# A change to a kernel

A Trainium2 kernel in raw Bass. Each change is traced through the code before it is run; then its result is given, and at the end why.

## The inputs

From the reference program:

~~~python
kernel_name = 'mk_adaln_d1_jaxref_r4_a360af'
_drawn_inputs = setup_inputs
def setup_inputs(seed: int=0):
    np.random.seed(seed)
    _w = jnp.asarray
    def _L0_attn_setup():
        import jax, jax.numpy as jnp
        import numpy as np
        EPS = 1e-15
        HEAD_DIM = 32
        PAD_VAL = 1.0
        key = jax.random.key(seed)
        k1, k2, k3, k4 = jax.random.split(key, 4)
        B, N, C = (2, 1024, 512)
        s = 1.0 / np.sqrt(C).astype(np.float32)
        x = jax.random.normal(k1, (B, N, C), jnp.float32)
        w_qkv = jax.random.normal(k2, (3 * C, C), jnp.float32) * s
        w_proj = jax.random.normal(k3, (C, C), jnp.float32) * s
        b_proj = jax.random.normal(k4, (C,), jnp.float32) * 0.01
        return {'x': x, 'w_qkv': w_qkv, 'w_proj': w_proj, 'b_proj': b_proj}
    _L0_attn_in = _L0_attn_setup()
    def _L0_ffn_setup():
        import jax, jax.numpy as jnp
        import numpy as np
        E = 8
        K = 2
        DIM = 512
        INTER = 352
        N_SHARED = 2
        STD = 0.02
        key = jax.random.key(seed)
        ks = jax.random.split(key, 9)
        B, S = (2, 512)
        return {'x': jax.random.normal(ks[0], (B, S, DIM), dtype=jnp.float32), 'gate_w': jax.random.normal(ks[1], (E, DIM), dtype=jnp.float32) * STD, 'router_bias': jnp.zeros((E,), dtype=jnp.float32), 'W1': jax.random.normal(ks[2], (E, DIM, INTER), dtype=jnp.float32) * STD, 'W3': jax.random.normal(ks[3], (E, DIM, INTER), dtype=jnp.float32) * STD, 'W2': jax.random.normal(ks[4], (E, INTER, DIM), dtype=jnp.float32) * STD, 'sw1': jax.random.normal(ks[5], (N_SHARED * INTER, DIM), dtype=jnp.float32) * STD, 'sw3': jax.random.normal(ks[6], (N_SHARED * INTER, DIM), dtype=jnp.float32) * STD, 'sw2': jax.random.normal(ks[7], (DIM, N_SHARED * INTER), dtype=jnp.float32) * STD}
    _L0_ffn_in = _L0_ffn_setup()
    _L0_c = _w((lambda *s: np.random.randn(*s).astype(np.float32) * 0.05)(4, 512))
    _L0_wmod = _w((lambda *s: np.random.randn(*s).astype(np.float32) * 0.05)(512, 6 * 512) * 512 ** (-0.5))
    _d = {'L0_attn_x': _L0_attn_in['x'], 'L0_attn_w_qkv': _L0_attn_in['w_qkv'], 'L0_attn_w_proj': _L0_attn_in['w_proj'], 'L0_attn_b_proj': _L0_attn_in['b_proj'], 'L0_ffn_gate_w': _L0_ffn_in['gate_w'], 'L0_ffn_router_bias': _L0_ffn_in['router_bias'], 'L0_ffn_W1': _L0_ffn_in['W1'], 'L0_ffn_W3': _L0_ffn_in['W3'], 'L0_ffn_W2': _L0_ffn_in['W2'], 'L0_ffn_sw1': _L0_ffn_in['sw1'], 'L0_ffn_sw3': _L0_ffn_in['sw3'], 'L0_ffn_sw2': _L0_ffn_in['sw2'], 'L0_c': _L0_c, 'L0_wmod': _L0_wmod}
    _x0 = _d['L0_attn_x']
    _d['L0_attn_x'] = jax.random.normal(jax.random.fold_in(jax.random.key(seed), 1), (4, 1024, 512), dtype=_x0.dtype)
    del _x0
    return _d
def setup_inputs(seed=0):
    import zlib
    import numpy as np
    out = dict(_drawn_inputs(seed))
    spreads = {'L0_ffn_router_bias': (0.0, 0.8)}
    factors = {'L0_attn_w_qkv': 5.444,
     'L0_attn_w_proj': 5.11,
     'L0_attn_b_proj': 8.0,
     'L0_ffn_gate_w': 8.0,
     'L0_ffn_W1': 7.974,
     'L0_ffn_W3': 7.808,
     'L0_ffn_W2': 7.806,
     'L0_ffn_sw1': 4.003,
     'L0_ffn_sw3': 3.918,
     'L0_ffn_sw2': 3.91,
     'L0_c': 2.848,
     'L0_wmod': 2.84}
    for name, (base, spread) in spreads.items():
        noise = np.random.default_rng([zlib.crc32(name.encode()), seed]).standard_normal(out[name].shape)
        drawn = base * np.exp(spread * noise) if base else spread * noise
        out[name] = jnp.asarray(drawn.astype(out[name].dtype))
    for name, factor in factors.items():
        out[name] = (out[name] * factor).astype(out[name].dtype)
    return out
~~~

## The kernel

This version passes the check below. Parts that the changes do not touch are left out, as marked.

~~~python
from contextlib import ExitStack
import concourse.bass as bass
from concourse import mybir
F32 = mybir.dt.float32
F16 = mybir.dt.float16
I32 = mybir.dt.int32
U32 = mybir.dt.uint32
ALU = mybir.AluOpType
ACT = mybir.ActivationFunctionType
AX = mybir.AxisListType
P = 128
B, N, C = 4, 1024, 512
HEAD = 32
T = B * N
TILES = T // P
BT = N // P
KC = C // P
E, TOP = 8, 2
INTER = 352
SHARED = 704
SH_TILES = 6
SH_HALF = SHARED - 5 * P
SLOT_TILES = (T * TOP + E * (P - 1)) // P
SLOTS = SLOT_TILES * P
SCALE = 64.0
# ... lines 26 to 39 left out
def setup(nc, m):
    with ExitStack() as ctx:
        sb = lambda name, shape, dt: ctx.enter_context(nc.sbuf_tensor(name, shape, dt))
# ... lines 43 to 45 left out
        stage = sb("stage", [P, 2, 3 * C], F32)
# ... lines 47 to 50 left out
        zero = sb("zero", [P, SLOT_TILES], I32)
        ps = [ctx.enter_context(nc.psum_tensor(f"ps_mod{j}", [B, C], F32)) for j in range(6)]
        sem = m.sem
        c_loaded, silu_done = sem("c_loaded"), sem("silu_done")
        wmod_loaded = [sem(f"wmod_loaded{k}") for k in range(KC)]
        stage_loaded = [sem(f"stage_loaded{k}") for k in range(2)]
# ... lines 57 to 63 stand in the diff
        with nc.Block() as block:
            @block.sync
            def _(sp):
# ... lines 67 to 69 left out
                sp.dma_start(bproj[:, :], m.b_proj.partition_broadcast(B)).then_inc(small_loaded, 16)
                sp.dma_start(gstage[:, :, :], m.gate_t.rearrange("(k p) e -> p k e", p=P)).then_inc(small_loaded, 16)
                for n, (src, _, w) in enumerate(pieces):
                    if n >= 2:
                        sp.wait_ge(stage_hi, n - 1)
                        sp.wait_ge(stage_lo, n - 1)
                    sp.dma_start(stage[:, n % 2, 0:w], src).then_inc(stage_loaded[n % 2], 16)
# ... lines 77 to 90 stand in the diff
                act.activation(sct[:, :, :], ct[:, :, :], ACT.Silu).then_inc(silu_done, 1)
                for n, (_, dst, w) in enumerate(pieces):
                    act.wait_ge(stage_loaded[n % 2], 16 * (n // 2 + 1))
                    act.activation(dst[:, 0, :], stage[:, n % 2, 0:w], ACT.Copy, scale=SCALE).then_inc(stage_hi, 1)
                act.wait_ge(small_loaded, 32)
                act.activation(m.gate[:, :, 0, :], gstage[:, :, :], ACT.Copy, scale=SCALE).then_inc(stage_hi, 1)
            @block.vector
            def _(v):
# ... lines 99 to 106 left out
                steps = 0
                def step(instruction):
                    nonlocal steps
                    steps += 1
                    instruction.then_inc(mod_step, 1)
                    v.wait_ge(mod_step, steps)
# ... lines 113 to 138 left out
            def _(pool):
                steps = 0
                def step(instruction):
                    nonlocal steps
# ... lines 143 to 149 stand in the diff
                step(pool.memset(m.heads[:, :], VK_SCALE))
                step(pool.affine_select(out=m.heads[:, :], in_=m.heads[:, :], compare_op=ALU.is_ge, fill=0.0,
# ... lines 152 to 159 left out
def front(nc, m):
    with ExitStack() as ctx:
        sb = lambda name, shape, dt: ctx.enter_context(nc.sbuf_tensor(name, shape, dt))
        pb = lambda name, shape: ctx.enter_context(nc.psum_tensor(name, shape, F32))
        sem = m.sem
# ... lines 165 to 193 left out
        with nc.Block() as block:
            @block.sync
            def _(sp):
                def load(b, c):
# ... lines 198 to 202 left out
                    sp.dma_start(xb[:, c % 4, :], m.x[bass.ds(i * P, P), :]).then_inc(x_loaded[c % 4], 16)
                def load_piece(b, c):
                    if not there(b, c):
                        return
                    i = 8 * b + c
                    if not (isinstance(b, int) and i < 2):
                        sp.wait_ge(s_lo, i - 1)
                    sp.dma_start(sstage[:, c % 2, :], m.sh_flat[:, bass.ds(i * PIECE, PIECE)]).then_inc(s_loaded[c % 2], 16)
# ... lines 211 to 229 left out
            def _(v):
# ... lines 231 to 287 left out
                def piece_low(b, c):
                    if not there(b, c):
                        return
                    i = 8 * b + c
                    v.wait_ge(s_hi, i + 1)
                    v.scalar_tensor_tensor(out=m.sh[:, 1, bass.ds(i * PIECE, PIECE)], in0=sstage[:, c % 2, :], scalar=SCALE,
                                           in1=m.sh[:, 0, bass.ds(i * PIECE, PIECE)], op0=ALU.mult, op1=ALU.subtract).then_inc(s_lo, 1)
# ... lines 295 to 337 left out
            def _(pe):
# ... lines 339 to 348 left out
                def project(b, c):
# ... lines 350 to 352 left out
                    first = isinstance(b, int) and i == 0
# ... lines 354 to 391 left out
def back(nc, m):
    with ExitStack() as ctx:
        sb = lambda name, shape, dt: ctx.enter_context(nc.sbuf_tensor(name, shape, dt))
        pb = lambda name, shape: ctx.enter_context(nc.psum_tensor(name, shape, F32))
        sem = m.sem
# ... lines 397 to 402 left out
        t1 = sb("t1", [P, C], F32)
# ... lines 404 to 413 left out
        m.rows = sb("rows_b", [P, B, 4, C], F32)
# ... lines 415 to 417 left out
        ot_done, ot_hi, ot_ready, y_done, t1_ready, x2_ready = sem("ot_done"), sem("ot_hi"), sem("ot_ready"), sem("y_done"), sem("t1_ready"), sem("x2_ready")
# ... lines 419 to 430 left out
        def over_tiles(eng, slot, rows=False):
# ... lines 432 to 444 left out
        with nc.Block() as block:
# ... lines 446 to 554 left out
            def _(act):
                def slot(t, c):
                    u, d = t - 1, c - 1
                    if there(u):
# ... lines 559 to 561 left out
                        act.activation(ot[:, d % 2, 0, :, :], ps_ot[:, :, :], ACT.Copy).then_inc(ot_hi, 1)
                    u, d = t - LAG_T, c - LAG_T
                    if there(u):
# ... lines 565 to 568 left out
                        act.activation(h2t[:, d % 2, 0, :, :], ps_ht[:, :, :], ACT.Copy).then_inc(h2t_hi, 1)
                    u, d = t - LAG_L, c - LAG_L
                    if there(u):
                        act.wait_ge(l_done, u + 1)
                        act.activation(m.logits[:, u, :], ps_l[:, :], ACT.Copy, scale=1.0 / SCALE).then_inc(l_ready, 1)
                    u, d = t - LAG_H2, c - LAG_H2
                    if there(u):
                        act.wait_ge(centred2_ready, u + 1)
                        act.wait_ge(rstd2_ready, u + 1)
                        act.activation(centred[:, d % 2, :], centred[:, d % 2, :], ACT.Copy, scale=rstd[:, d % 2, :]).then_inc(scaled_ready, 1)
                over_tiles(act, slot)
            @block.tensor
            def _(pe):
                def slot(t, c):
# ... lines 583 to 606 left out
                    if there(u):
# ... lines 608 to 613 left out
                        mm.then_inc(y_done, 1)
# ... lines 615 to 626 left out
def shared_steps(nc, m, ctx, tag, first):
    sb = lambda name, shape, dt: ctx.enter_context(nc.sbuf_tensor(name + tag, shape, dt))
    sem = lambda name: m.sem(name + tag)
    CH = 2 * P
# ... lines 631 to 645 stand in the diff
    def load_h(sp, n, c):
        if not (isinstance(n, int) and n < 2):
            sp.wait_ge(up_done, J * (n - 1))
# ... lines 649 to 662 stand in the diff
        if not (isinstance(n, int) and i < 2):
            act.wait_ge(at_ready, i - 1)
        if j < J - 1:
# ... lines 666 to 672 stand in the diff
        i = J * n + j
        w = P if j < J - 1 else SH_HALF
        act.wait_ge(act_done, i + 1)
        if j == 0 and not is_first(n):
            act.wait_ge(y_done, 2 * n)
        act.activation(at[0:w, j, 0, :], act_sb[0:w, j % 2, :], ACT.Copy).then_inc(at_hi, 1)
    def multiply(v, n, c, j):
        i = J * n + j
        v.wait_ge(silu_done, i + 1)
        if j < J - 1:
            v.scalar_tensor_tensor(out=act_sb[:, j % 2, :], in0=ps_h[j % 2][:, 1, :], scalar=1.0 / SCALE,
                                   in1=act_sb[:, j % 2, :], op0=ALU.mult, op1=ALU.mult).then_inc(act_done, 1)
        else:
            v.wait_ge(h3c_done, n + 1)
            v.tensor_tensor(act_sb[0:SH_HALF, j % 2, :], h3c[0:SH_HALF, :], act_sb[0:SH_HALF, j % 2, :], ALU.mult).then_inc(act_done, 1)
    def low(v, n, c, j):
        w = P if j < J - 1 else SH_HALF
        v.wait_ge(at_hi, J * n + j + 1)
        v.tensor_tensor(at[0:w, j, 1, :], act_sb[0:w, j % 2, :], at[0:w, j, 0, :], ALU.subtract).then_inc(at_ready, 1)
# ... lines 692 to 704 stand in the diff
            pe.wait_ge(ht_loaded[c % 2], 32 * (n // 2 + 1))
        if not (isinstance(n, int) and i < 2):
            pe.wait_ge(act_done, i - 1)
        parts = 2 if j < J - 1 else 1
# ... lines 709 to 715 left out
    def down(pe, n, c):
        for j0, j1 in ((0, J - 1), (J - 1, J)):
            pe.wait_ge(at_ready, J * n + j1)
            for t in range(2):
                if j0 == 0 and not is_first(n):
                    pe.wait_ge(t1_done, 2 * n - 1 + t)
                for j in range(j0, j1):
                    w = P if j < J - 1 else SH_HALF
                    lo = KC * 2 * SHARED + j * C
                    tok = slice(t * P, (t + 1) * P)
                    mm = split_matmul(nc, ps_y[t][:, :], (at[0:w, j, 0, tok], at[0:w, j, 1, tok]),
# ... lines 727 to 734 stand in the diff
        sb = lambda name, shape, dt: ctx.enter_context(nc.sbuf_tensor(name, shape, dt))
        sem = m.sem
# ... lines 737 to 743 stand in the diff
            flat, used = places[e]
            size = shape[0] * (shape[1] if len(shape) > 1 else 1) * (shape[2] if len(shape) > 2 else 1) * (1 if dt == F16 else 2)
            places[e][1] += size
            assert places[e][1] <= 3 * 2 * C
            piece = flat[0:rows, used:used + size]
            piece = piece if dt == F16 else piece.bitcast(dt)
            names = "abc"[:len(shape)]
            return piece.rearrange(f"p ({' '.join(names)}) -> p {' '.join(names)}", **dict(zip(names, shape)))
        scores = view(E - 1, (TILES, E), F32)
        sel = view(E - 1, (TILES, E), F32)
        top = view(E - 1, (TILES, 8), F32)
        index = view(E - 1, (TILES, 8), U32)
        choice = view(E - 1, (TOP, TILES, E), F32)
        both = view(E - 2, (TILES, E), F16)
# ... lines 758 to 782 stand in the diff
        idx_copied = sem("idx_copied")
        scattered = [sem(f"scattered{j}") for j in range(2)]
# ... lines 785 to 790 stand in the diff
                src = (m.w1_d, m.w3_d)[which][bass.ds(e, 1), k * P:(k + 1) * P, :].rearrange("o p n -> (o p) n")
                return src, m.w13[:, e, k, :, which * INTER:(which + 1) * INTER], P, INTER
            k = q - 2 * KC
            rows = min(P, INTER - k * P)
            src = m.w2_d[bass.ds(e, 1), k * P:k * P + rows, :].rearrange("o p n -> (o p) n")
            return src, m.w2[0:rows, e, k, :, :], rows, C
        def over_chunks(eng, chunk):
            for n in (0, 1):
                chunk(n, n)
            with eng.Fori(1, CHUNKS // 2 - 1) as pair:
                for c in range(2):
                    chunk(2 * pair + c, c)
# ... lines 803 to 809 stand in the diff
                for b in range(2):
                    sp.dma_start(gb[:, b, :], m.mod_d[b, 5 * C:6 * C].partition_broadcast(P)).then_inc(gb_loaded, 16)
                sp.dma_start(bias[:, :], m.router_bias.partition_broadcast(P)).then_inc(gb_loaded, 16)
                s.load_h(sp, 0, 0)
# ... lines 814 to 846 stand in the diff
            def _(v):
                steps = 0
                def step(instruction):
                    nonlocal steps
# ... lines 851 to 857 stand in the diff
                    nonlocal steps
                    for t in range(TILES):
# ... lines 860 to 869 stand in the diff
                        step(v.tensor_tensor(choice[:, k, :, :], expert_no[:, :].unsqueeze(1).to_broadcast([P, TILES, E]),
                                             indexf[:, k, :].unsqueeze(2).to_broadcast([P, TILES, E]), ALU.is_equal))
                        step(v.tensor_tensor(sel[:, :, :], choice[:, k, :, :], scores[:, :, :], ALU.mult))
                        step(v.reduce_sum(m.weight[:, k, :], sel[:, :, :], AX.X))
                    step(v.tensor_tensor(wsum[:, :], m.weight[:, 0, :], m.weight[:, 1, :], ALU.add))
                    step(v.tensor_scalar(wsum[:, :], wsum[:, :], SUM_EPS, None, ALU.max))
                    step(v.reciprocal(wsum[:, :], wsum[:, :]))
                    for k in range(TOP):
                        step(v.tensor_tensor(m.weight[:, k, :], m.weight[:, k, :], wsum[:, :], ALU.mult))
                    v.tensor_tensor(both[:, :, :], choice[:, 0, :, :], choice[:, 1, :, :], ALU.add).then_inc(both_ready, 1)
                def place():
                    v.wait_ge(ranks_done, 2)
                    rank = ps_r[:, 0, :].rearrange("p (t e) -> p t e", e=E)
                    total = ps_r[:, 1, :].rearrange("p (t e) -> p e t", e=E)
                    pos = sel
                    run = top[:, :, :].rearrange("p t e -> p (t e)").rearrange("p (e t) -> p e t", e=E)
                    for e in range(E):
                        step(v.tensor_tensor_scan(run[:, e, :], onesf[:, :], total[:, e, :], 0.0, ALU.mult, ALU.add))
                    step(v.tensor_scalar(padded[:, :], run[:, :, TILES - 1], float(P - 1), None, ALU.add))
                    step(v.tensor_copy(count_i[:, :], padded[:, :]))
                    step(v.tensor_scalar(count_i[:, :], count_i[:, :], -P, None, ALU.bitwise_and))
                    step(v.tensor_copy(padded[:, :], count_i[:, :]))
                    step(v.tensor_tensor_scan(ends[:, :], onesf[:, 0:E], padded[:, :], 0.0, ALU.mult, ALU.add))
                    step(v.tensor_tensor(starts[:, :], ends[:, :], padded[:, :], ALU.subtract))
                    step(v.tensor_tensor(run, run, starts[:, :].unsqueeze(2).to_broadcast([P, E, TILES]), ALU.add))
                    step(v.tensor_tensor(run, run, total, ALU.subtract))
                    step(v.tensor_tensor(pos[:, :, :], rank, run.rearrange("p e t -> p t e"), ALU.add))
                    for k in range(TOP):
                        step(v.tensor_tensor(scores[:, :, :], choice[:, k, :, :], pos[:, :, :], ALU.mult))
                        step(v.reduce_sum(slotf[:, k, :], scores[:, :, :], AX.X))
                    step(v.tensor_copy(m.slot[:, :, :], slotf[:, :, :]))
                    step(v.tensor_scalar(entry[:, :, :], m.slot[:, :, :], P - 1, None, ALU.bitwise_and))
                    step(v.tensor_scalar(entry[:, :, :], entry[:, :, :], float(SLOT_TILES), None, ALU.mult))
                    step(v.tensor_scalar(entry_tile[:, :, :], m.slot[:, :, :], P.bit_length() - 1, None, ALU.logical_shift_right))
                    v.tensor_tensor(entry[:, :, :], entry[:, :, :], entry_tile[:, :, :], ALU.add).then_inc(slots_ready, 1)
                    step(v.tensor_tensor(passed[:, :, :], ends[0:1, :].unsqueeze(1).to_broadcast([1, SLOT_TILES, E]),
                                         tile_at[:, :].unsqueeze(2).to_broadcast([1, SLOT_TILES, E]), ALU.is_le))
                    step(v.reduce_sum(eidf[:, :], passed[:, :, :], AX.X))
# ... lines 908 to 929 stand in the diff
                def chunk(n, c):
                    for j in range(SH_TILES):
                        s.up(pe, n, c, j)
                    s.down(pe, n, c)
# ... lines 934 to 941 left out
            def _(pool):
                pool.iota(expert_no[:, :], [[1, E]], base=0, channel_multiplier=0, allow_small_or_imprecise_dtypes=True).then_inc(consts, 1)
                pool.iota(tile_at[:, :], [[P, SLOT_TILES]], base=0, channel_multiplier=0, allow_small_or_imprecise_dtypes=True).then_inc(consts, 1)
                pool.iota(token[:, :], [[P, TILES]], base=0, channel_multiplier=1).then_inc(consts, 1)
# ... lines 946 to 948 left out
                pool.affine_select(out=before[:, :], in_=ones[:, :], compare_op=ALU.is_gt, fill=0.0,
# ... lines 950 to 971 stand in the diff
    with ExitStack() as ctx:
        sb = lambda name, shape, dt: ctx.enter_context(nc.sbuf_tensor(name, shape, dt))
        pb = lambda name, shape: ctx.enter_context(nc.psum_tensor(name, shape, F32))
        sem = m.sem
# ... lines 976 to 1001 left out
        with nc.Block() as block:
            @block.gpsimd
            def _(pool):
                def gather(t, c):
# ... lines 1006 to 1010 left out
                    pool.tensor_copy(g_idx[:, c % 2, :], m.slot_token[:, bass.ds(t, 1)]).then_inc(g_idx_copied, 1)
                    pool.wait_ge(g_idx_copied, t + 1)
                    carry_waits(pool, m.spare[:, :])
                    pool.indirect_dma_start(g[:, c % 2, :], None, m.h2_d,
                                            bass.IndirectOffsetOnAxis(ap=g_idx[:, c % 2, :], axis=0)).then_inc(gathered[c % 2], 16)
                over_tiles(pool, gather)
            @block.sync
            def _(sp):
                def slot(t, c):
                    u, d = t - 1, c - 1
                    if there(u):
                        sp.wait_ge(ey_ready, u + 1)
                        sp.dma_start(m.y_d[bass.ds(u * P, P), :], y[:, d % 2, :]).then_inc(y_stored[d % 2], 16)
                over_tiles(sp, slot)
                sp.wait_ge(y_stored[0], 16 * ((SLOT_TILES + 1) // 2))
                sp.wait_ge(y_stored[1], 16 * (SLOT_TILES // 2))
            @block.scalar
            def _(act):
                def x_high(t, c):
# ... lines 1030 to 1034 left out
                    act.activation(xt[:, c % 2, 0, :, :], ps_x[:, :, :], ACT.Copy).then_inc(xt_hi, 1)
# ... lines 1036 to 1077 left out
            def _(pe):
# ... lines 1079 to 1087 left out
                def up(t, c):
                    expert = pe.value_load(m.eid[0:1, bass.ds(t, 1)], min_val=0, max_val=E - 1)
                    pe.wait_ge(xt_ready, t + 1)
                    for which, ps, done in ((0, ps_h1, h1_done), (1, ps_h3, h3_done)):
                        if later(t, 1):
                            pe.wait_ge(e_act, t)
                        cols = slice(which * INTER, (which + 1) * INTER)
# ... lines 1095 to 1099 left out
                        mm.then_inc(done, 1)
# ... lines 1101 to 1108 left out
                def down(t, c):
# ... lines 1110 to 1130 left out
def combine(nc, m):
    with ExitStack() as ctx:
# ... lines 1133 to 1150 stand in the diff
            with eng.Fori(1, CHUNKS // 2 - 1) as pair:
                for c in range(2):
                    chunk(2 * pair + c, c)
            for c in range(2):
                chunk(CHUNKS - 2 + c, c)
        with nc.Block() as block:
            @block.sync
            def _(sp):
                for b in range(B):
                    sp.dma_start(gb[:, b, :], m.mod_d[b, 5 * C:6 * C].partition_broadcast(P)).then_inc(gb_loaded, 16)
                s.load_h(sp, 0, 0)
# ... lines 1162 to 1188 stand in the diff
                over_chunks(pool, chunk)
# ... lines 1190 to 1237 stand in the diff
            def _(pe):
                def chunk(n, c):
                    for j in range(SH_TILES):
                        s.up(pe, n, c, j)
                    s.down(pe, n, c)
                over_chunks(pe, chunk)
def adaln_block(nc, x, wqkv_t, wproj_t, b_proj, gate_t, router_bias, w1_d, w3_d, w2_d, sh_flat, c_t, wmod_d, out):
# ... lines 1245 to 1247 left out
    with ExitStack() as ctx:
        m.sem = lambda name: ctx.enter_context(nc.semaphore(name))
        dram = lambda name, shape, dt: nc.dram_tensor(name, shape, dt).ap()
        m.x2_d, m.x2s_d, m.h2_d = dram("x2_d", (T, C), F32), dram("x2s_d", (T, C), F32), dram("h2_d", (T, C), F32)
        m.h2t_d, m.y_d = dram("h2t_d", (TILES, P, 2 * C), F16), dram("y_d", (SLOTS, C), F32)
        m.mod_d, m.gab_d, m.table = dram("mod_d", (B, 6 * C), F32), dram("gab_d", (B, C), F32), dram("table", (SLOTS, 1), I32)
        def sb(name, shape, dt, stack=ctx):
            return stack.enter_context(nc.sbuf_tensor(name, shape, dt))
# ... lines 1256 to 1259 left out
        m.slot = sb("slot", [P, TOP, TILES], I32)
# ... lines 1261 to 1275 left out
                m.rows = sb("rows", [P, B, 2, C], F32, projections)
# ... lines 1277 to 1285 left out
def kernel(L0_attn_x, L0_attn_w_qkv, L0_attn_w_proj, L0_attn_b_proj, L0_ffn_gate_w, L0_ffn_router_bias, L0_ffn_W1,
# ... lines 1287 to 1294 left out
    up = np.concatenate(turns, axis=1).reshape(KC, P, 2 * SHARED).transpose(1, 0, 2).reshape(P, -1)
    down = np.zeros((SH_TILES * P, C), sw2.dtype)
    down[:SHARED] = sw2
    down = down.reshape(SH_TILES, P, C).transpose(1, 0, 2).reshape(P, -1)
# ... lines 1299 to 1312 left out
~~~

## The check

Each version is built for the chip and then run in the instruction-level simulator with its race detector on. The run must end, and the outputs must be finite and agree with the reference within bounds. A version can fail by a data race, a semaphore race, a deadlock, NaN or inf, wrong values, a read of memory that it has not written, or a refusal by the build. The simulator fills memory that was never written with NaN and refuses most reads of bytes that still belong to an earlier tile.

## Change 1, to the kernel above

~~~diff
--- before.py
+++ after.py
@@ -57,7 +57,7 @@
         stage_hi, stage_lo = sem("stage_hi"), sem("stage_lo")
         small_loaded, mod_done, mod_step = sem("small_loaded"), sem("mod_done"), sem("mod_step")
         mod_ready, mod_stored = sem("mod_ready"), sem("mod_stored")
-        rows_loaded, zeroed, table_cleared = sem("rows_loaded"), sem("zeroed"), sem("table_cleared")
+        rows_loaded = sem("rows_loaded")
         const_step = sem("const_step")
         pieces = [(m.wqkv_t[k * P:(k + 1) * P, :], m.wqkv[:, k, :, :], 3 * C) for k in range(KC)]
         pieces += [(m.wproj_t[k * P:(k + 1) * P, :], m.wproj[:, k, :, :], C) for k in range(KC)]
@@ -77,14 +77,13 @@
                 sp.wait_ge(mod_ready, 1)
                 sp.dma_start(m.mod_d, mod[:, :]).then_inc(mod_stored, 16)
                 sp.dma_start(m.gab_d, gate_tmp[:, 0:C]).then_inc(mod_stored, 16)
-                sp.wait_ge(zeroed, 1)
-                sp.dma_start(m.table.rearrange("(p t) o -> p (t o)", p=P), zero[:, :]).then_inc(table_cleared, 16)
+                sp.wait_ge(const_step, 1)
+                sp.dma_start(m.table.rearrange("(p t) o -> p (t o)", p=P), zero[:, :]).then_inc(rows_loaded, 16)
                 sp.wait_ge(mod_stored, 32)
                 for b in range(B):
                     for r, src in ((SA, m.mod_d[b, 0:C]), (CA, m.mod_d[b, C:2 * C])):
                         sp.dma_start(m.rows[:, b, r, :], src.partition_broadcast(P)).then_inc(rows_loaded, 16)
-                sp.wait_ge(rows_loaded, 16 * 2 * B)
-                sp.wait_ge(table_cleared, 16)
+                sp.wait_ge(rows_loaded, 16 * (2 * B + 1))
             @block.scalar
             def _(act):
                 act.wait_ge(c_loaded, 16)
@@ -143,7 +142,7 @@
                     steps += 1
                     instruction.then_inc(const_step, 1)
                     pool.wait_ge(const_step, steps)
-                pool.memset(zero[:, :], 0).then_inc(zeroed, 1)
+                step(pool.memset(zero[:, :], 0))
                 step(pool.memset(m.ident[:, :], 0.0))
                 step(pool.affine_select(out=m.ident[:, :], in_=m.ident[:, :], compare_op=ALU.not_equal, fill=1.0,
                                         base=0, pattern=[[-1, P]], channel_multiplier=1))
@@ -631,15 +630,18 @@
     s = Parts()
     ht = sb("s_ht", [P, 2, 2, 2, KC, P], F16)
     act_sb = sb("s_act", [P, 2, CH], F32)
-    h3c = sb("s_h3c", [P, CH], F32)
     at = sb("s_at", [P, SH_TILES, 2, CH], F16)
-    xs = sb("s_xs", [P, C], F32)
+    xs = sb("s_xs", [P, 2, C], F32)
     t1 = sb("s_t1", [P, C], F32)
+    h3c = t1[:, 0:CH]
+    s.xs = xs
     ps_h = [ctx.enter_context(nc.psum_tensor(f"s_ps_h{j}{tag}", [P, 2, CH], F32)) for j in range(2)]
     ps_y = [ctx.enter_context(nc.psum_tensor(f"s_ps_y{j}{tag}", [P, C], F32)) for j in range(2)]
     ht_loaded = [sem(f"s_ht_loaded{j}") for j in range(2)]
     up_done, silu_done, h3c_done, act_done, at_hi, at_ready = sem("s_up_done"), sem("s_silu"), sem("s_h3c"), sem("s_act"), sem("s_at_hi"), sem("s_at_ready")
-    y_done, t1_done, xs_loaded, xs_ready, s.xs_stored = sem("s_y_done"), sem("s_t1"), sem("s_xs_loaded"), sem("s_xs_ready"), sem("s_xs_stored")
+    y_done, t1_done, xs_ready = sem("s_y_done"), sem("s_t1"), sem("s_xs_ready")
+    xs_loaded = s.xs_loaded = [sem(f"s_xs_loaded{j}") for j in range(2)]
+    xs_stored = s.xs_stored = [sem(f"s_xs_stored{j}") for j in range(2)]
     J = SH_TILES
     def is_first(n, j=0):
         return isinstance(n, int) and n == 0 and j == 0
@@ -649,14 +651,15 @@
         for t in range(2):
             sp.dma_start(ht[:, c % 2, t, :, :, :].rearrange("p s k n -> p (s k n)"),
                          m.h2t_d[bass.ds(2 * (n + first) + t, 1), :, :].rearrange("o p n -> (o p) n")).then_inc(ht_loaded[c % 2], 16)
-    def residual(sp, n, c):
+    def load_x(sp, n, c):
         for t in range(2):
-            rows = bass.ds((2 * (n + first) + t) * P, P)
-            if not is_first(n, t):
-                sp.wait_ge(s.xs_stored, 16 * (2 * n + t))
-            sp.dma_start(xs[:, :], m.x2_d[rows, :]).then_inc(xs_loaded, 16)
+            if not is_first(n):
+                sp.wait_ge(xs_stored[t], 16 * n)
+            sp.dma_start(xs[:, t, :], m.x2_d[bass.ds((2 * (n + first) + t) * P, P), :]).then_inc(xs_loaded[t], 16)
+    def store_x(sp, n, c, to):
+        for t in range(2):
             sp.wait_ge(xs_ready, 2 * n + t + 1)
-            sp.dma_start(m.x2s_d[rows, :], xs[:, :]).then_inc(s.xs_stored, 16)
+            sp.dma_start(to[bass.ds((2 * (n + first) + t) * P, P), :], xs[:, t, :]).then_inc(xs_stored[t], 16)
     def activate(act, n, c, j):
         i = J * n + j
         act.wait_ge(up_done, i + 1)
@@ -666,7 +669,7 @@
             act.activation(act_sb[:, j % 2, :], ps_h[j % 2][:, 0, :], ACT.Silu, scale=1.0 / SCALE).then_inc(silu_done, 1)
         else:
             if not is_first(n):
-                act.wait_ge(act_done, J * n)
+                act.wait_ge(xs_ready, 2 * n)
             act.activation(h3c[0:SH_HALF, :], ps_h[j % 2][SH_HALF:P, 0, :], ACT.Copy, scale=1.0 / SCALE).then_inc(h3c_done, 1)
             act.activation(act_sb[0:SH_HALF, j % 2, :], ps_h[j % 2][0:SH_HALF, 0, :], ACT.Silu, scale=1.0 / SCALE).then_inc(silu_done, 1)
     def high(act, n, c, j):
@@ -692,13 +695,14 @@
     def add(v, n, c, t):
         i = 2 * n + t
         v.wait_ge(y_done, i + 1)
+        v.wait_ge(act_done, J * (n + 1))
         if not is_first(n, t):
             v.wait_ge(xs_ready, i)
         v.scalar_tensor_tensor(out=t1[:, :], in0=ps_y[t][:, :], scalar=1.0 / SCALE, in1=s.gb_row(n),
                                op0=ALU.mult, op1=ALU.mult).then_inc(t1_done, 1)
         v.wait_ge(t1_done, i + 1)
-        v.wait_ge(xs_loaded, 16 * (i + 1))
-        v.tensor_tensor(xs[:, :], t1[:, :], xs[:, :], ALU.add).then_inc(xs_ready, 1)
+        s.wait_x(v, n, t)
+        v.tensor_tensor(xs[:, t, :], t1[:, :], xs[:, t, :], ALU.add).then_inc(xs_ready, 1)
     def up(pe, n, c, j):
         i = J * n + j
         if j == 0:
@@ -727,8 +731,8 @@
                                       (m.sh[0:w, 0, lo:lo + C], m.sh[0:w, 1, lo:lo + C]), j == 0, j == J - 1)
                 if j1 == J:
                     mm.then_inc(y_done, 1)
-    s.load_h, s.residual, s.activate, s.high, s.multiply, s.low, s.add, s.up, s.down = (
-        load_h, residual, activate, high, multiply, low, add, up, down)
+    s.load_h, s.load_x, s.store_x, s.activate, s.high, s.multiply, s.low, s.add, s.up, s.down = (
+        load_h, load_x, store_x, activate, high, multiply, low, add, up, down)
     return s
 def route(nc, m):
     with ExitStack() as ctx:
@@ -737,7 +741,9 @@
         s = shared_steps(nc, m, ctx, "_b", 0)
         gb = sb("gb_b", [P, 2, C], F32)
         s.gb_row = lambda n: gb[:, n // 4, :]
-        stage = sb("w_stage", [P, 2, C], F32)
+        s.wait_x = lambda v, n, t: v.wait_ge(s.xs_loaded[t], 16 * (n + 1))
+        RING = 4
+        stage = sb("w_stage", [P, RING, C], F32)
         bias = sb("bias", [P, E], F32)
         places = {e: [m.w2[:, e, :, :, :].rearrange("p k s n -> p (k s n)"), 0] for e in (E - 2, E - 1)}
         def view(e, shape, dt, rows=P):
@@ -758,25 +764,25 @@
         before = view(E - 2, (P,), F16)
         ones = view(E - 2, (P,), F16)
         passed = view(E - 2, (SLOT_TILES, E), F32, 1)
-        indexf = sb("indexf", [P, TOP, TILES], F32)
+        indexf = view(E - 2, (TOP, TILES), F32)
         expert_no = sb("expert_no", [P, E], F32)
         onesf = sb("onesf", [P, TILES], F32)
-        wsum = sb("wsum", [P, TILES], F32)
+        wsum = view(E - 2, (TILES,), F32)
         count_i = sb("count_i", [P, E], I32)
         padded = sb("padded", [P, E], F32)
         ends = sb("ends", [P, E], F32)
         starts = sb("starts", [P, E], F32)
-        slotf = sb("slotf", [P, TOP, TILES], F32)
-        tile_at = sb("tile_at", [1, SLOT_TILES], F32)
-        eidf = sb("eidf", [1, SLOT_TILES], F32)
+        slotf = view(E - 2, (TOP, TILES), F32)
+        tile_at = view(E - 2, (SLOT_TILES,), F32, 1)
+        eidf = view(E - 2, (SLOT_TILES,), F32, 1)
         token = sb("token", [P, TILES], I32)
         entry = sb("entry", [P, TOP, TILES], I32)
         entry_tile = sb("entry_tile", [P, TOP, TILES], I32)
-        sc_idx = sb("sc_idx", [P, 2, 1], I32)
-        sc_tok = sb("sc_tok", [P, 2, 1], I32)
+        sc_idx = sb("sc_idx", [P, 2 * TOP, 1], I32)
+        sc_tok = sb("sc_tok", [P, 2 * TOP, 1], I32)
         ps_r = ctx.enter_context(nc.psum_tensor("ps_r", [P, 2, TILES * E], F32))
         gb_loaded = sem("gb_loaded")
-        w_loaded = [sem(f"w_loaded{j}") for j in range(2)]
+        w_loaded = [sem(f"w_loaded{j}") for j in range(RING)]
         w_hi, w_lo = sem("w_hi"), sem("w_lo")
         scores_ready, r_step, both_ready, ranks_done = sem("scores_ready"), sem("r_step"), sem("both_ready"), sem("ranks_done")
         consts, slots_ready = sem("consts"), sem("slots_ready")
@@ -785,6 +791,7 @@
         table_loaded = sem("table_loaded")
         CHUNKS = TILES // 4
         WP = 2 * KC + 3
+        TURN = WP + 1
         def piece(e, q):
             if q < 2 * KC:
                 k, which = q // 2, q % 2
@@ -803,7 +810,7 @@
             for c in range(2):
                 chunk(CHUNKS - 2 + c, c)
         def pieces_beside(j):
-            return range(2 * j, min(2 * j + 2, WP))
+            return range(2 * j, 2 * j + 2)
         with nc.Block() as block:
             @block.sync
             def _(sp):
@@ -814,33 +821,39 @@
                 def chunk(n, c):
                     if not (isinstance(n, int) and n == CHUNKS - 1):
                         s.load_h(sp, n + 1, c + 1)
-                    s.residual(sp, n, c)
+                    s.load_x(sp, n, c)
+                    s.store_x(sp, n, c, m.x2s_d)
                 over_chunks(sp, chunk)
-                sp.wait_ge(s.xs_stored, 16 * 2 * CHUNKS)
+                for t in range(2):
+                    sp.wait_ge(s.xs_stored[t], 16 * CHUNKS)
             @block.scalar
             def _(act):
-                def load_piece(n, c, q):
-                    g, gc = WP * n + q, WP * c + q
-                    if not (isinstance(n, int) and g < 2):
-                        act.wait_ge(w_lo, g - 1)
+                def load_piece(n, q):
+                    if q >= RING:
+                        act.wait_ge(w_lo, WP * n + q - RING + 1)
+                    elif not (isinstance(n, int) and n == 0):
+                        last = max(range(q, WP, RING))
+                        act.wait_ge(w_lo, WP * n - WP + last + 1)
                     src, _, rows, cols = piece(n, q)
-                    act.dma_start(stage[0:rows, gc % 2, 0:cols], src).then_inc(w_loaded[gc % 2], 16)
-                def piece_high(n, c, q):
-                    g, gc = WP * n + q, WP * c + q
-                    if q + 1 < WP:
-                        load_piece(n, c, q + 1)
-                    elif not (isinstance(n, int) and n == CHUNKS - 1):
-                        load_piece(n + 1, c + 1, 0)
+                    act.dma_start(stage[0:rows, q % RING, 0:cols], src).then_inc(w_loaded[q % RING], 16)
+                def piece_high(n, q):
+                    if q + RING - 1 < WP:
+                        load_piece(n, q + RING - 1)
+                    elif q + RING - 1 >= TURN and not (isinstance(n, int) and n == CHUNKS - 1):
+                        load_piece(n + 1, q + RING - 1 - TURN)
+                    if q == WP:
+                        return
                     _, dst, rows, cols = piece(n, q)
-                    act.wait_ge(w_loaded[gc % 2], 16 * ((WP * c + q) // 2 + 1) + 16 * WP * ((n - c) // 2))
-                    act.activation(dst[:, 0, :], stage[0:rows, gc % 2, 0:cols], ACT.Copy, scale=SCALE).then_inc(w_hi, 1)
+                    act.wait_ge(w_loaded[q % RING], 16 * (n * len(range(q % RING, WP, RING)) + q // RING + 1))
+                    act.activation(dst[:, 0, :], stage[0:rows, q % RING, 0:cols], ACT.Copy, scale=SCALE).then_inc(w_hi, 1)
                 def chunk(n, c):
                     for j in range(SH_TILES):
                         s.activate(act, n, c, j)
                         s.high(act, n, c, j)
                         for q in pieces_beside(j):
-                            piece_high(n, c, q)
-                load_piece(0, 0, 0)
+                            piece_high(n, q)
+                for q in range(RING - 1):
+                    load_piece(0, q)
                 act.activation(scores[:, :, :], m.logits[:, :, :], ACT.Sigmoid).then_inc(scores_ready, 1)
                 over_chunks(act, chunk)
             @block.vector
@@ -851,7 +864,7 @@
                     steps += 1
                     instruction.then_inc(r_step, 1)
                     v.wait_ge(r_step, steps)
-                def choose():
+                def find_top():
                     v.wait_ge(scores_ready, 1)
                     v.wait_ge(gb_loaded, 48)
                     step(v.tensor_tensor(sel[:, :, :], scores[:, :, :], bias[:, :].unsqueeze(1).to_broadcast([P, TILES, E]), ALU.add))
@@ -860,10 +873,13 @@
                         v.max(top[:, t, :], sel[:, t, :]).then_inc(r_step, 1)
                     steps += TILES
                     v.wait_ge(r_step, steps)
+                def find_index():
+                    nonlocal steps
                     for t in range(TILES):
                         v.max_index(index[:, t, :], top[:, t, :], sel[:, t, :]).then_inc(r_step, 1)
                     steps += TILES
                     v.wait_ge(r_step, steps)
+                def weigh():
                     v.wait_ge(consts, 5)
                     for k in range(TOP):
                         step(v.tensor_copy(indexf[:, k, :], index[:, :, k]))
@@ -908,22 +924,23 @@
                     step(v.tensor_scalar(eidf[:, :], eidf[:, :], float(E - 1), None, ALU.min))
                     step(v.tensor_copy(m.eid[:, :], eidf[:, :]))
                 def piece_low(n, c, q):
-                    g, gc = WP * n + q, WP * c + q
                     _, dst, rows, cols = piece(n, q)
-                    v.wait_ge(w_hi, g + 1)
-                    v.scalar_tensor_tensor(out=dst[:, 1, :], in0=stage[0:rows, gc % 2, 0:cols], scalar=SCALE, in1=dst[:, 0, :],
+                    v.wait_ge(w_hi, WP * n + q + 1)
+                    v.scalar_tensor_tensor(out=dst[:, 1, :], in0=stage[0:rows, q % RING, 0:cols], scalar=SCALE, in1=dst[:, 0, :],
                                            op0=ALU.mult, op1=ALU.subtract).then_inc(w_lo, 1)
                 def chunk(n, c):
                     for j in range(SH_TILES):
                         s.multiply(v, n, c, j)
                         s.low(v, n, c, j)
                         for q in pieces_beside(j):
-                            piece_low(n, c, q)
+                            if q < WP:
+                                piece_low(n, c, q)
+                        if isinstance(n, int):
+                            if (n, j) in beside:
+                                beside[n, j]()
                     for t in range(2):
                         s.add(v, n, c, t)
-                    if isinstance(n, int) and n == 0:
-                        place()
-                choose()
+                beside = {(0, 0): find_top, (0, 1): find_index, (0, 2): weigh, (1, 0): place}
                 over_chunks(v, chunk)
             @block.tensor
             def _(pe):
@@ -950,22 +967,25 @@
                                    base=0, pattern=[[1, P]], channel_multiplier=-1).then_inc(consts, 1)
                 pool.wait_ge(consts, 6)
                 pool.wait_ge(slots_ready, 1)
-                def scatter(t, k, first):
-                    if not first:
-                        pool.wait_ge(scattered[k], 16 * t)
-                    pool.tensor_copy(sc_idx[:, k, :], entry[:, k, bass.ds(t, 1)]).then_inc(idx_copied, 1)
-                    pool.tensor_copy(sc_tok[:, k, :], token[:, bass.ds(t, 1)]).then_inc(idx_copied, 1)
+                def scatter(pair, c, k):
+                    t, r = 2 * pair + c, TOP * c + k
+                    if k == 0 and not (isinstance(pair, int) and pair == 0):
+                        pool.wait_ge(scattered[c], 16 * TOP * pair)
+                    pool.tensor_copy(sc_idx[:, r, :], entry[:, k, bass.ds(t, 1)]).then_inc(idx_copied, 1)
+                    pool.tensor_copy(sc_tok[:, r, :], token[:, bass.ds(t, 1)]).then_inc(idx_copied, 1)
                     pool.wait_ge(idx_copied, 2 * (TOP * t + k + 1))
                     carry_waits(pool, m.spare[:, :])
-                    pool.indirect_dma_start(m.table, bass.IndirectOffsetOnAxis(ap=sc_idx[:, k, :], axis=0),
-                                            sc_tok[:, k, :], None).then_inc(scattered[k], 16)
-                for k in range(TOP):
-                    scatter(0, k, True)
-                with pool.Fori(1, TILES) as t:
+                    pool.indirect_dma_start(m.table, bass.IndirectOffsetOnAxis(ap=sc_idx[:, r, :], axis=0),
+                                            sc_tok[:, r, :], None).then_inc(scattered[c], 16)
+                for c in range(2):
                     for k in range(TOP):
-                        scatter(t, k, False)
-                for k in range(TOP):
-                    pool.wait_ge(scattered[k], 16 * TILES)
+                        scatter(0, c, k)
+                with pool.Fori(1, TILES // 2) as pair:
+                    for c in range(2):
+                        for k in range(TOP):
+                            scatter(pair, c, k)
+                for c in range(2):
+                    pool.wait_ge(scattered[c], 16 * TOP * TILES // 2)
                 pool.dma_start(m.slot_token[:, :], m.table.rearrange("(p t) o -> p (t o)", p=P)).then_inc(table_loaded, 16)
                 pool.wait_ge(table_loaded, 16)
 def experts(nc, m):
@@ -1133,18 +1153,20 @@
         sb = lambda name, shape, dt: ctx.enter_context(nc.sbuf_tensor(name, shape, dt))
         sem = m.sem
         CHUNKS = TILES // 4
-        PER = TILES // CHUNKS
+        PER = 4
         s = shared_steps(nc, m, ctx, "_d", CHUNKS)
         gb = sb("gb_d", [P, B, C], F32)
         s.gb_row = lambda n: gb[:, (n + CHUNKS) // 4, :]
         y_idx = sb("y_idx", [P, PER, TOP, 1], I32)
         y = sb("y_rows", [P, PER, TOP, C], F32)
-        xc = sb("xc", [P, PER, C], F32)
+        xc = sb("xc", [P, 2, C], F32)
         gb_loaded = sem("gb_loaded_d")
-        y_idx_copied, combined, c_step = sem("y_idx_copied"), sem("combined"), sem("c_step")
+        y_idx_copied, combined, merged, c_step = sem("y_idx_copied"), sem("combined"), sem("merged"), sem("c_step")
         y_loaded = [sem(f"y_loaded{j}") for j in range(PER)]
-        xc_loaded = [sem(f"xc_loaded{j}") for j in range(PER)]
-        out_stored = [sem(f"out_stored{j}") for j in range(PER)]
+        out_stored = [sem(f"out_stored{j}") for j in range(2)]
+        s.wait_x = lambda v, n, t: v.wait_ge(merged, 2 * n + t + 1)
+        def tile(n, j):
+            return 2 * n + j if j < 2 else 2 * n + j - 2 + TILES // 2
         def over_chunks(eng, chunk):
             for n in (0, 1):
                 chunk(n, n)
@@ -1162,27 +1184,28 @@
                 def chunk(n, c):
                     if not (isinstance(n, int) and n == CHUNKS - 1):
                         s.load_h(sp, n + 1, c + 1)
-                    s.residual(sp, n, c)
+                    s.load_x(sp, n, c)
+                    s.store_x(sp, n, c, m.out)
                 over_chunks(sp, chunk)
+                for t in range(2):
+                    sp.wait_ge(s.xs_stored[t], 16 * CHUNKS)
             @block.gpsimd
             def _(pool):
                 def fetch(n, j):
-                    t = PER * n + j
                     if not (isinstance(n, int) and n == 0):
-                        pool.wait_ge(out_stored[j], 16 * n)
+                        if j < 2:
+                            pool.wait_ge(out_stored[j], 16 * n)
+                        else:
+                            pool.wait_ge(merged, 2 * n + j - 3)
                     for k in range(TOP):
-                        pool.tensor_copy(y_idx[:, j, k, :], m.slot[:, k, bass.ds(t, 1)]).then_inc(y_idx_copied, 1)
-                    if j % 2 == 0:
-                        if isinstance(n, int) and PER * n + j >= TILES // 2:
-                            pool.wait_ge(s.xs_stored, 16 * (PER * n + j + 2 - TILES // 2))
-                        elif not isinstance(n, int):
-                            pool.wait_ge(s.xs_stored, 16 * (2 * n - 2))
-                    pool.wait_ge(y_idx_copied, TOP * (t + 1))
+                        pool.tensor_copy(y_idx[:, j, k, :], m.slot[:, k, bass.ds(tile(n, j), 1)]).then_inc(y_idx_copied, 1)
+                    pool.wait_ge(y_idx_copied, TOP * (PER * n + j + 1))
                     carry_waits(pool, m.spare[:, :])
                     for k in range(TOP):
                         pool.indirect_dma_start(y[:, j, k, :], None, m.y_d,
                                                 bass.IndirectOffsetOnAxis(ap=y_idx[:, j, k, :], axis=0)).then_inc(y_loaded[j], 16)
-                    pool.dma_start(xc[:, j, :], m.x2s_d[bass.ds(t * P, P), :]).then_inc(xc_loaded[j], 16)
+                    if j < 2:
+                        pool.dma_start(xc[:, j, :], m.x2s_d[bass.ds(tile(n, j) * P, P), :]).then_inc(y_loaded[j], 16)
                 def chunk(n, c):
                     for j in range(PER):
                         fetch(n, j)
@@ -1190,48 +1213,43 @@
             @block.scalar
             def _(act):
                 def store(n, j):
-                    t = PER * n + j
-                    act.wait_ge(combined, t + 1)
-                    act.dma_start(m.out[bass.ds(t * P, P), :], y[:, j, 1, :]).then_inc(out_stored[j], 16)
+                    act.wait_ge(combined, 2 * n + j + 1)
+                    act.dma_start(m.out[bass.ds(tile(n, j) * P, P), :], y[:, j, 1, :]).then_inc(out_stored[j], 16)
                 def chunk(n, c):
-                    last = isinstance(n, int) and n == CHUNKS - 1
                     for j in range(SH_TILES):
                         s.activate(act, n, c, j)
                         s.high(act, n, c, j)
-                        if 1 <= j <= PER and not last:
+                        if 1 <= j <= 2:
                             store(n, j - 1)
-                    if last:
-                        for j in range(PER):
-                            store(n, j)
                 over_chunks(act, chunk)
-                for j in range(PER):
+                for j in range(2):
                     act.wait_ge(out_stored[j], 16 * CHUNKS)
             @block.vector
             def _(v):
                 def combine_tile(n, j):
-                    t = PER * n + j
-                    v.wait_ge(y_loaded[j], 16 * TOP * (n + 1))
+                    t = tile(n, j)
+                    done = 3 * (PER * n + j)
+                    v.wait_ge(y_loaded[j], 16 * (TOP + 1 if j < 2 else TOP) * (n + 1))
                     v.tensor_scalar(y[:, j, 0, :], y[:, j, 0, :], m.weight[:, 0, bass.ds(t, 1)], None, ALU.mult).then_inc(c_step, 1)
-                    v.wait_ge(c_step, 3 * t + 1)
+                    v.wait_ge(c_step, done + 1)
                     v.scalar_tensor_tensor(out=y[:, j, 1, :], in0=y[:, j, 1, :], scalar=m.weight[:, 1, bass.ds(t, 1)],
                                            in1=y[:, j, 0, :], op0=ALU.mult, op1=ALU.add).then_inc(c_step, 1)
-                    v.wait_ge(c_step, 3 * t + 2)
+                    v.wait_ge(c_step, done + 2)
                     v.tensor_tensor(y[:, j, 1, :], y[:, j, 1, :], gb[:, t // BT, :], ALU.mult).then_inc(c_step, 1)
-                    v.wait_ge(c_step, 3 * t + 3)
-                    v.wait_ge(xc_loaded[j], 16 * (n + 1))
-                    v.tensor_tensor(y[:, j, 1, :], y[:, j, 1, :], xc[:, j, :], ALU.add).then_inc(combined, 1)
+                    v.wait_ge(c_step, done + 3)
+                    if j < 2:
+                        v.tensor_tensor(y[:, j, 1, :], y[:, j, 1, :], xc[:, j, :], ALU.add).then_inc(combined, 1)
+                    else:
+                        v.wait_ge(s.xs_loaded[j - 2], 16 * (n + 1))
+                        v.tensor_tensor(s.xs[:, j - 2, :], y[:, j, 1, :], s.xs[:, j - 2, :], ALU.add).then_inc(merged, 1)
                 def chunk(n, c):
-                    last = isinstance(n, int) and n == CHUNKS - 1
                     for j in range(SH_TILES):
                         s.multiply(v, n, c, j)
                         s.low(v, n, c, j)
-                        if j < PER and not last:
+                        if j < PER:
                             combine_tile(n, j)
                     for t in range(2):
                         s.add(v, n, c, t)
-                    if last:
-                        for j in range(PER):
-                            combine_tile(n, j)
                 v.wait_ge(gb_loaded, 16 * B)
                 over_chunks(v, chunk)
             @block.tensor
~~~

### Trace

1. Hunks in order.
   - Setup: `zeroed` and `table_cleared` go. The table clear now waits `const_step` and counts on `rows_loaded`. The memset of `zero` becomes a `step`.
   - `shared_steps`: `h3c` becomes `t1[:, 0:CH]`, `xs` becomes `[P, 2, C]`, `xs_loaded`/`xs_stored` are per `t`, `residual` splits into `load_x`/`store_x`, and waits in `activate` and `add` change.
   - Route: `stage` becomes a ring of 4 with `w_loaded[4]`. Five small tensors become views in `m.w2`. `choose` splits in three and runs beside chunk 0, with `place` at (1, 0). The scatter uses 4 slots.
   - Combine: `xc` is `[P, 2, C]`, `merged` is new, `xc_loaded` goes, tiles are renumbered, and shared tiles 16..31 are stored straight to `m.out`.

2. Setup. Pool's first step takes `const_step` to 1, and each later step follows its own wait, so `sp.wait_ge(const_step, 1)` can be met only by the memset. `rows_loaded` gets 16 from the table clear plus 2·4 row loads, 144 in all. The one printed wait is `16 * (2 * B + 1)` = 144, the full total, so mixing the DMAs is harmless.

3. Can ACT overwrite `t1` through `h3c` while the adds use it? In chunk n, j = 5, ACT waits `xs_ready` ≥ 2n. The second add of chunk n-1 brings exactly 2n, and that instruction is the last reader of `t1`. In the other direction `add` waits `act_done` ≥ 6(n+1), which the j = 5 `multiply` reading `h3c` completes. At n = 0 nothing precedes. Vector runs the adds of n-1 before chunk n, and those need only ACT's work of chunk n-1, so no cycle forms. `multiply` reads `h3c[0:64]` and `act_sb[0:64]`, both starting at partition 0.

4. `xs` in route. `load_x` at n = 3 waits `xs_stored[t]` ≥ 48, i.e. three stores. `wait_x` wants `xs_loaded[t]` ≥ 64, four loads. `store_x` waits `xs_ready` ≥ 2n+t+1. Each semaphore has one DMA in flight. The tail waits 128 on both, matching 8 chunks. SP's `load_h(n+1)` comes first and needs `up_done` ≥ 6n, which chunk n-1 gives.

5. Ring counts, with WP = 11 and TURN = 12. The prologue loads pieces 0, 1, 2. `piece_high` at q = 0..7 loads 3..10, q = 8 loads nothing, and q = 9, 10, 11 load 0, 1, 2 of n+1. Every piece is loaded once.
   - Slot reuse: q = 4 waits `w_lo` ≥ 11n+1, so `piece_low` 0 is done. For the next expert, last = 8, 9, 10, 7 for q = 0..3, the true last users. Piece 0 of n+1 waits 11n+9.
   - Loaded counts: slots 0, 1, 2 carry 3 pieces per expert and slot 3 carries 2 (3 and 7). For n = 2, q = 7 the wait is 16·(4+1+1) = 96, the sixth load of slot 3.
   - At n = 7 the next load is suppressed, and q = 11 returns before `piece` is called.

6. Does ACT wait on a Vector instruction that waits on ACT? At j = 4, q = 9, ACT waits for `piece_low` 8. Vector needs `at_hi` and `w_hi` for piece 8, both issued earlier. At q = 11 ACT waits for `piece_low` 10, after `piece_high` 10. At q = 1 it waits for `piece_low` 0, before Vector's `find_top`, whose inputs come from ACT's initial Sigmoid and SP's loads. All orders go forward.

7. Routing moved beside the chunks. Where does TensorE wait for `both_ready`? That code is in the omitted lines after its `chunk` definition. If it stood ahead of TensorE's chunk 0, `multiply(0, 0)` would never be fed. If it stands after `down` of chunk 0, `weigh` at (0, 2) precedes it and `place` at (1, 0) follows it. The printed lines do not settle which, and this risk remains. The old `place` after chunk 0 fits the second arrangement.

8. Data kept across the split: `sel` and `top` lie in expert 7's `w2`. ACT and Vector write experts 0 and 1 until `place` ends, and expert 6's `w2` is reached only in chunk 6. Vector runs `place` to its end before `piece_low` of any later chunk. Could ACT reach expert 6 first? Its loads wait `w_lo` values that Vector produces after `place`. Pool's scatter reads `entry` and `token`, which stay separate tensors.

9. View capacity in expert 6: `both` 256, `before` 128, `ones` 128, `passed` 71·8·2 = 1136, then 128 + 64 + 128 + 142 + 142 gives 2252, below 3072. Every F32 offset is even, so 4-byte aligned. `tile_at` is written by Pool's iota and read after `v.wait_ge(consts, 5)`.

10. Scatter. Pair 1, c = 0 waits `scattered[0]` ≥ 32, both DMAs of pair 0. `idx_copied` at t = 3, k = 1 wants 16, and 8 scatters have made 16 copies. The end waits 16·2·32//2 = 512 per c, which is 16 pairs of two. Waits always take the full total. Slots differ between entries, so the four in flight write separate rows.

11. SBUF in route, bytes per partition: `w13` 90112, `w2` 49152, `sh` 34816, together 174080. Locals are `ht` 8192, `act_sb` 2048, `at` 6144, `xs` 4096, `t1` 2048, `gb` 4096, `stage` 8192 and small ones 992, together 35808. The sum is 209888. Logits, weight, slot, eid and slot_token add 2104, giving 211992 against the about 208 KiB on the Trainium skill's SBUF page. About 800 bytes remain for `ident`, `spare` and whatever else persists; those declarations are omitted. An F32 `ident` (512) would fit. Tight, not shown to overflow.

12. Combine tiles: j < 2 gives 2n+j (0..15), j ≥ 2 gives 2n+j-2+16 (16..31). `load_x` with first = 8 reads rows 2(n+8)+t, the same tiles as j = 2+t. The first half reads `x2s_d`, stored in route, while the second takes `x2_d` plus expert rows plus shared output. Each output tile is written once.

13. Combine semaphores. At n = 3: `y_loaded[0]` wants 16·3·4 = 192, three DMAs per turn; `y_loaded[2]` wants 128. Pool's reuse wait for j = 2 is `merged` ≥ 5, the value from chunk 2's j = 2, and for j = 3 it is 6. For j < 2 it waits `out_stored[j]` ≥ 48, which also follows Vector's read of `xc`. `c_step` runs 3(4n+j)+1..+3 in order. `add` waits `merged` ≥ 2n+t+1 before touching `xs[:, t, :]`.

14. ACT's `store(n, 1)` after j = 2 needs `combined` 2n+2, made by Vector after j = 1. Vector's `combine_tile(n, 2)` needs `load_x(n)`, which needs the stores of n-1, already enabled by its adds. No cycle. Semaphore totals: 8 names removed, 7 added.

15. Weighing: no fault follows from the printed lines. The riskiest new access is `h3c` inside `t1`, closed by `act.wait_ge(xs_ready, 2 * n)` and `v.wait_ge(act_done, J * (n + 1))`. Residual risks are the hidden place of the rank matmuls (deadlock) and the narrow SBUF margin (refusal). The forecast is a pass.

Verdict before the run: it passes the check (chance of passing: 85 in 100).

### Result

The version passed the check.

## Why change 1 passed

A near version deadlocked:

~~~text
DeadlockException: Deadlock detected!
simulate(): machine quiescent with 22 timeline(s) still parked — deadlock:
  core 0 I-4613: parked on SemWait { wait: SyncWait { sync_type: semaphore, id: 188, ant_name: Some("s_xs_ready_b"), wait_mode: sem_ge_imm, wait_value: Some(1), wait_reg: None }, receive_overhead_ns: 0 }
  core 0 I-4808: parked on SemWait { wait: SyncWait { sync_type: semaphore, id: 199, ant_name: Some("w_lo"), wait_mode: sem_ge_imm, wait_value: Some(9), wait_reg: None }, receive_overhead_ns: 4 }
[cut]
~~~

From that version to this one:

~~~diff
--- before.py
+++ after.py
@@ -792,4 +792,5 @@
         CHUNKS = TILES // 4
         WP = 2 * KC + 3
+        TURN = WP + 1
         def piece(e, q):
             if q < 2 * KC:
@@ -810,5 +811,5 @@
                 chunk(CHUNKS - 2 + c, c)
         def pieces_beside(j):
-            return range(2 * j, min(2 * j + 2, WP))
+            return range(2 * j, 2 * j + 2)
         with nc.Block() as block:
             @block.sync
@@ -839,6 +840,8 @@
                     if q + RING - 1 < WP:
                         load_piece(n, q + RING - 1)
-                    elif not (isinstance(n, int) and n == CHUNKS - 1):
-                        load_piece(n + 1, q + RING - 1 - WP)
+                    elif q + RING - 1 >= TURN and not (isinstance(n, int) and n == CHUNKS - 1):
+                        load_piece(n + 1, q + RING - 1 - TURN)
+                    if q == WP:
+                        return
                     _, dst, rows, cols = piece(n, q)
                     act.wait_ge(w_loaded[q % RING], 16 * (n * len(range(q % RING, WP, RING)) + q // RING + 1))
@@ -931,5 +934,6 @@
                         s.low(v, n, c, j)
                         for q in pieces_beside(j):
-                            piece_low(n, c, q)
+                            if q < WP:
+                                piece_low(n, c, q)
                         if isinstance(n, int):
                             if (n, j) in beside:
~~~

The easiest place to break was the weight ring's step from one expert to the next. ACT issues its code in order, and `load_piece` waits on `w_lo` before the `activation` in `piece_high`. A load must therefore never wait for a piece whose `w_hi` comes later on ACT.

In the near version, q = 8 at n = 0 called `load_piece(n + 1, q + RING - 1 - WP)`, which is piece 0 of expert 1. Its last slot user is piece 8, so ACT waited for `w_lo` ≥ 9. That ninth increment needs `v.wait_ge(w_hi, 9)`, and the `activation` for piece 8 stood behind ACT's own wait. The message prints exactly `w_lo` with value 9. The parked `s_xs_ready_b` ≥ 1 is likely SP's `store_x` in chunk 0, waiting for Vector's first add, which was stuck behind it.

Here `q + RING - 1 >= TURN` moves that load to q = 9, after piece 8's `activation`. Pieces 1 and 2 load at q = 10 and 11, waiting for 11n+10 and 11n+11, both already fed. Turn q = 11 exists because `pieces_beside` no longer clips at `WP`, and `if q == WP: return` with `if q < WP:` keeps it from touching an absent piece.

The deciding rule, ACT running in program order, comes from the code's waits and the skill's strict FIFO statement.

On a chip. No chip run of this version is shown, and a pass in the simulator leaves that open.

The trace in hindsight. The forecast was right. Steps 5 and 6 decided it: they put pieces 0, 1, 2 of the next expert at q = 9, 10, 11 and found `piece_high` 8 ahead of the wait for `piece_low` 8. The near version's message confirms that this ordering is what matters. Recounted: the view total is 2252 of 3072, the SBUF sum is 211992 of about 208 KiB, `scattered` ends at 512, and `y_loaded[0]` at n = 3 wants 192. Step 7 rested on left-out TensorE lines and step 11 on left-out declarations. The pass settles both doubts for this build and simulator run: no deadlock around `both_ready`, and no refusal for space.

To carry over. When a staging ring prefetches across a turn, check for each load that the slot's last user has already been issued on the same in-order engine before the load's wait.
